# A change to a kernel

A Trainium2 kernel in raw Bass. Each change is traced through the code before it is run; then its result is given, and at the end why.

## The inputs

From the reference program:

~~~python
kernel_name = 'mk_adaln_ffn_d4_seqx_r8_c55d27'
~~~

The reference program's inputs, by name, type and shape:

~~~text
x: float32 [64, 32, 512]
itok_B_3_7: int32 [64]
itok_B_2_6: int32 [64]
itok_Bx16_0_63: int32 [64, 16]
itok_B_207_1644: int32 [64]
itok_B_0_30: int32 [64]
L0_cond_weight: float32 [8, 512, 512]
L0_ffn_gate_w: float32 [512, 8]
L0_ffn_up_w: float32 [512, 1024]
L0_ffn_down_w: float32 [1024, 512]
L0_ffn_fc1_w: float32 [512, 256]
L0_ffn_fc2_w: float32 [256, 512]
L0_ffn_expert_w: float32 [256, 256]
L0_ffn_ln_gamma: float32 [512]
L0_ffn_ln_beta: float32 [512]
L1_cond_W_gate: float32 [1376, 512]
L1_cond_W_up: float32 [1376, 512]
L1_cond_W_down: float32 [512, 1376]
L1_cond_A_gate: float32 [1, 16, 16, 512]
L1_cond_B_gate: float32 [1, 16, 1376, 16]
L1_cond_A_up: float32 [1, 16, 16, 512]
L1_cond_B_up: float32 [1, 16, 1376, 16]
L1_cond_A_down: float32 [1, 16, 16, 1376]
L1_cond_B_down: float32 [1, 16, 512, 16]
L1_ffn_W_base: float32 [512, 512]
L1_ffn_b_base: float32 [512]
L1_ffn_W_gate: float32 [8, 512]
L1_ffn_W_thr: float32 [1, 512]
L1_ffn_b_thr: float32 [1]
L1_ffn_A: float32 [8, 16, 512]
L1_ffn_B: float32 [8, 512, 16]
L2_cond_Wq: float32 [4096, 512]
L2_cond_Wk: float32 [1024, 512]
L2_cond_Wv: float32 [1024, 512]
L2_cond_Wo: float32 [512, 4096]
L2_cond_q_norm_w: float32 [128]
L2_cond_k_norm_w: float32 [128]
L2_cond_k_cache: float32 [64, 32, 8, 128]
L2_cond_v_cache: float32 [64, 32, 8, 128]
L2_ffn_W_base: float32 [512, 512]
L2_ffn_b_base: float32 [512]
L2_ffn_W_router: float32 [8, 512]
L2_ffn_A: float32 [8, 16, 512]
L2_ffn_B: float32 [8, 512, 16]
L3_cond_weights: float32 [32, 32, 32]
L3_ffn_W: float32 [512, 512]
L3_ffn_bias: float32 [512]
L3_ffn_A: float32 [16, 16, 512]
L3_ffn_Bf: float32 [16, 512, 16]
L3_ffn_coeffs: float32 [16]
L3_ffn_scales: float32 [16]
~~~

## The kernel

This version passes the check below. Parts that the changes do not touch are left out, as marked.

~~~python
from contextlib import ExitStack
import itertools
import numpy as np
import concourse.bass as bass
from concourse import mybir
F32 = mybir.dt.float32
F32R = mybir.dt.float32r
I32 = mybir.dt.int32
U32 = mybir.dt.uint32
ALU = mybir.AluOpType
ACT = mybir.ActivationFunctionType
AX = mybir.AxisListType.X
P = 128
NT = 16
NB = 64
D = 512
FT = 11
SCALE = 1.0 / float(np.sqrt(128))
S_ = slice(None)
class Stage:
    def __init__(self, nc, name):
        self.nc, self.name = nc, name
        self.mem, self.marks = ExitStack(), ExitStack()
        self.sems = []
    def sb(self, name, shape, dt=F32):
        return self.mem.enter_context(self.nc.sbuf_tensor(f"{self.name}_{name}", shape, dt))
    def ps(self, name, shape):
        return self.mem.enter_context(self.nc.psum_tensor(f"{self.name}_{name}", shape, F32))
    def pair(self, name, shape):
        return self.sb(name + "H", shape, F32R), self.sb(name + "L", shape, F32R)
    def sem(self, name):
        s = self.marks.enter_context(self.nc.semaphore(f"{self.name}_{name}"))
        self.sems.append(s)
        return s
    def slots(self, name, n, shape, dt=F32, each=1, sems=None, bufs=None):
        return Slots(self, name, n, shape, dt, each, sems, bufs)
    def const(self, name, shape, dt=F32):
        return self.sb(name, shape, dt), self.sem(name)
    def clear(self, sp):
        for s in self.sems:
            sp.sem_clear(s)
class Slots:
    def __init__(self, st, name, n, shape, dt, each, sems, bufs):
        self.n, self.each = n, each
        self.bufs = bufs or [st.sb(f"{name}{i}", shape, dt) for i in range(n)]
        self.sems = sems or [st.sem(f"{name}{i}") for i in range(n)]
    def __getitem__(self, k):
        return self.bufs[k % self.n]
    def sem(self, k):
        return self.sems[k % self.n]
    def at(self, k, part=None):
        return 16 * (self.each * (k // self.n) + (part or self.each))
    def landed(self, k, part=None):
        return self.sem(k), self.at(k, part)
class Chain:
    def __init__(self, sem):
        self.sem, self.n = sem, 0
    def mark(self):
        self.n += 1
        return self.sem, 1
    def last(self):
        return self.sem, self.n
class Weights:
    def __init__(self, st, n, cols, tiles, name="stage", pooled=True, own=0, bufs=None, sems=None):
        self.tiles, self.pooled, self.own = tiles, pooled, own
        self.raw = st.slots(name, n, [P, cols], bufs=bufs, sems=sems)
# ... lines 67 to 86 left out
    def fetch(self, sp, k):
        if k >= self.raw.n:
            self.ready(sp, k - self.raw.n)
        sp.dma_start(self.view(k), self.tiles[k][2]).then_inc(self.raw.sem(k), 16)
# ... lines 91 to 94 left out
        h, l, _ = self.tiles[k]
        e.wait_ge(self.hi, k + 1)
        e.tensor_tensor(l, self.view(k), h.bitcast(F32), ALU.subtract).then_inc(self.lo_g if self.by_pool(k) else self.lo_v, 1)
class Front:
    def __init__(self, st, src, ident, ahead, dst, banks, sems=None, name="front", first=0, bufs=None):
        self.src, self.ident, self.dst, self.first = src, ident, dst, first
        self.nat = st.slots(name + "_nat", ahead, [P, D], sems=sems, bufs=bufs)
        self.ps = [b[:, :].rearrange("p (a n) -> p a n", a=4) for b in banks]
        self.turned, self.hi, self.lo = st.sem(name + "_turned"), st.sem(name + "_hi"), st.sem(name + "_lo")
    def fetch(self, sp, t):
        z = t - self.first
# ... lines 106 to 116 stand in the diff
        if z >= 2:
            pe.wait_ge(self.lo, z - 1)
        for k in range(4):
            i = pe.transpose(self.ps[t % 2][:, k, :], self.nat[z][:, k * P:(k + 1) * P], self.ident[:, :])
        i.then_inc(self.turned, 1)
    def high(self, act, t):
        act.wait_ge(self.turned, t - self.first + 1)
# ... lines 124 to 137 left out
    for _ in range(n):
# ... lines 139 to 141 left out
def fetch_base(sp, S, A, kind, k):
    sp.dma_start(S["quarters"][k].rearrange("p (a n) -> p a n", a=1), rows_of(A[f"base{kind}"], k, 1)).then_inc(S["base_in"][kind][k], 16)
def rows_of(ap, k0, kn):
    return ap.rearrange("(k p) o -> p k o", p=P)[:, k0:k0 + kn, :]
def row_bc(ap, n):
    return ap.rearrange("(a n) -> a n", a=1).broadcast_to([P, n])
def l0_cond(nc, A, S):
    st = Stage(nc, "l0c")
    NG = NB // 4 + 6
    NL = 4 * NG
    xs = st.sb("xs", [P, 4, 2048])
    W = st.pair("w", [P, 4, 8, D])
# ... lines 154 to 171 stand in the diff
    w_hi, w_lo = st.sem("w_hi"), st.sem("w_lo")
    step, placed, tab_mm, tabled = (st.sem(n) for n in ("step", "placed", "tab_mm", "tabled"))
    x_hi, x_lo, mm, copied = st.sem("x_hi"), st.sem("x_lo"), st.sem("mm"), st.sem("copied")
    ident, ident_in = S["ident"]
    early = [S["ring"][:, 1024 * k:1024 * k + 1024] for k in range(3)]
# ... lines 177 to 180 left out
    with nc.Block() as block:
        @block.sync
        def _(sp):
            def matrices(qs):
                for q in qs:
                    k, a = q // 4, 2 * (q % 4)
                    sp.dma_start(w_tile(W[1], q).bitcast(F32),
                                 A["w0t"][a:a + 2, k * P:(k + 1) * P, :].rearrange("a p n -> p a n")).then_inc(w_in[q], 16)
            matrices(range(4))
# ... lines 190 to 210 stand in the diff
            def high(s):
                if s >= NG:
                    return
                if s >= NX:
                    act.wait_ge(mm, s - NX + 1)
                if s % 2 == 0:
                    act.reg_load(r[0:min(8, NL - 4 * s)], src[0:1, 4 * s:min(4 * s + 8, NL)])
                for j in range(4):
                    v = act.snap(r[4 * (s % 2) + j], min_val=0, max_val=NB - 1)
                    act.activation(lane(xm[s % NX][0], j), xs[:, :, bass.ds(v * 32, 32)], ACT.Copy).then_inc(x_hi, 1)
# ... lines 221 to 225 left out
            act.wait_ge(tabled, 1)
# ... lines 227 to 234 left out
            for k in range(3):
                act.wait_ge(S["up_in"][k], 16)
                act.activation(S["up_high"][:, k, :], early[k], ACT.Copy).then_inc(S["up_hi"], 1)
        @block.vector
        def _(dve):
            r = [dve.alloc_register(f"dvelane{m}") for m in range(8)]
            steps = Chain(step)
            def low(s):
# ... lines 243 to 246 left out
                for j in range(4):
# ... lines 248 to 250 left out
                    dve.tensor_tensor(l, xs[:, :, bass.ds(v * 32, 32)], h.bitcast(F32), ALU.subtract).then_inc(x_lo, 1)
# ... lines 252 to 255 left out
            def evict(s):
# ... lines 257 to 259 left out
                dve.tensor_copy(y[s][:, :], banks[s % 8][:, :]).then_inc(copied, 1)
            for z in (idr_in, idc_in, iota_in, icol_in):
                dve.wait_ge(z, 16)
            dve.tensor_copy(row[:, 0:NB], idr[:, :]).then_inc(*steps.mark())
            dve.tensor_copy(val[:, 1:2], idc[:, :]).then_inc(*steps.mark())
            dve.wait_ge(*steps.last())
            dve.scalar_tensor_tensor(row[:, 0:NB], row[:, 0:NB], 64.0, iota[:, 0:NB], ALU.mult, ALU.add).then_inc(*steps.mark())
            dve.scalar_tensor_tensor(val[:, 3:4], val[:, 1:2], 64.0, icol[:, :], ALU.mult, ALU.add).then_inc(*steps.mark())
            dve.wait_ge(*steps.last())
            dve.tensor_scalar(row[:, 0:NB], row[:, 0:NB], val[:, 3:4], None, ALU.is_lt).then_inc(*steps.mark())
            dve.wait_ge(*steps.last())
            dve.reduce_sum(val[:, 4:5], row[:, 0:NB], AX).then_inc(*steps.mark())
            dve.wait_ge(*steps.last())
# ... lines 273 to 285 stand in the diff
                low(s)
            for k in range(1, 4):
                weights(k)
            low(8)
            for s in range(NG):
                evict(s)
                low(s + NX)
# ... lines 293 to 304 stand in the diff
                return [pe.snap(r[m], min_val=0, max_val=7) * D for m in range(n)]
            def group(s, k, passes, first=False, last=False):
                at = own[s % 8] + k * 8 * D
                for m in passes:
                    a, z = xm[s % NX][m == 1], W[m == 2]
                    i = pe.matmul(banks[s % 8][:, :], a[:, k, :], z[:, :, :, :].rearrange("p k a n -> p (k a n)")[:, bass.ds(at, D)],
                                  start=first and m == passes[0], stop=last and m == passes[-1])
# ... lines 312 to 318 left out
            for s in range(8):
                pe.wait_ge(x_lo, 4 * s + 4)
# ... lines 321 to 330 left out
            for s in range(8, NG):
                pe.wait_ge(x_lo, 4 * s + 4)
                pe.wait_ge(copied, s - 7)
# ... lines 334 to 341 left out
class Lead:
    def __init__(self, S, mem):
        def tile(name, shape, dt=F32R):
            return mem.enter_context(S["nc"].sbuf_tensor("lead_" + name, shape, dt))
        ring = S["ring"]
        tile("ring_room", [P, 3072], F32)
        tile("upH_room", [P, 4, 1024])
        self.up = [S["up_high"], tile("upL", [P, 4, 1024])]
        self.fc1 = [tile("fc1" + q, [P, 4, 256]) for q in "HL"]
        self.mix = tile("mix", [P, 3072])
        self.y0 = tile("y0", [P, 2 * 4 * D])
        self.ring = [ring[:, 1024 * i:1024 * i + 1024] for i in range(3)]
        self.rows = ring[:, 0:2 * FT * P].rearrange("p (m n) -> p m n", m=2)
        self.bm, self.ids = tile("bm", [P, 256], F32), tile("ids", [1, NB], I32)
        self.banks = [mem.enter_context(S["nc"].psum_tensor(f"bank{i}", [P, D], F32)) for i in range(8)]
# ... lines 357 to 362 left out
        self.nat = [self.mix[:, 2048 + 512 * i:2560 + 512 * i].bitcast(F32) for i in range(2)]
# ... lines 364 to 371 left out
def l0_ffn(nc, A, S, before):
    st = Stage(nc, "l0f")
    ident, ident_in = S["ident"]
    lead = S["lead"]
    up, fc1 = lead.up, lead.fc1
# ... lines 377 to 380 left out
    rows = st.sb("rows", [P, P])
# ... lines 382 to 386 left out
    gam, gam_in = st.const("gam", [P, D])
    bet, bet_in = st.const("bet", [P, D])
    def part(pair, name, k0, kn):
        return *sl(pair, S_, slice(k0, k0 + kn), S_), rows_of(A[name], k0, kn)
    w = Weights(st, 3, 1024, [part(up, "up", k, 1) for k in range(4)] +
                [part(ex, "exT", 0, 2), part(fc2, "fc2", 0, 2), part(fc1, "fc1", 0, 4),
                 (gw[:, :, 0:8], gw[:, :, 8:16], rows_of(A["gw"], 0, 4))] +
# ... lines 394 to 400 stand in the diff
                            for f in (2, 3, 0, 1) for m, n in enumerate(("wgT", "wuT"))] +
                 [(lead.aw[:, 8 * m:8 * m + 4, h], lead.aw[:, 8 * m + 4:8 * m + 8, h], rows_of(A[n], 0, 4)[:, :, h])
                  for m, n in enumerate(("agT", "auT")) for h in halves], name="stage2", pooled=False, bufs=front.nat.bufs[2:4])
    tokens = Front(st, S["x1"], ident, 2, lambda t: sl(fc1, S_, S_, slice(t * P, (t + 1) * P)), lead.banks[6:8],
                   name="tokens", bufs=front.nat.bufs[0:2])
    ids1_in, bm_in, stacked = st.sem("ids1_in"), st.sem("bm_in"), st.sem("stacked")
    rb, sh = S["quarters"][0:2], S["quarters"][2:4]
    xr = st.slots("xr", 3, [P, D], each=2)
# ... lines 409 to 413 left out
        st.sem(n) for n in ("fc_mm", "lat_hi", "lat_lo", "gate_mm", "rows_set", "row_copied", "row_turned", "logit", "top", "pair_sum"))
# ... lines 415 to 418 left out
    before_y, y_uses = S["y0_stores"]
    def extra(m):
        return {1: range(4, 8), 2: (8,), 3: (9,), 4: (10,), 5: (11,)}.get(m, ())
# ... lines 422 to 444 left out
            pe.wait_ge(summed, 4 * cb + t + 1)
    def bank(cb, i):
        return pw[(22 * cb + i) % 6]
# ... lines 448 to 453 stand in the diff
                if tt < NT:
                    if tt >= 3:
                        sp.wait_ge(*xr.landed(tt - 3, 2))
                    sp.dma_start(xr[tt][:, :], A["x"][tt * P:(tt + 1) * P, :]).then_inc(xr.sem(tt), 16)
            def lead_in(tt):
                if tt == 9:
                    sp.wait_ge(front.turned, NT)
# ... lines 461 to 464 left out
                if tt == 10:
                    w.ready_to(sp, 11)
                    sp.wait_ge(ids1_in, 16)
                    r8 = [sp.alloc_register(f"rows{m}") for m in range(8)]
                    sp.reg_load(r8, lead.ids[0:1, 0:8])
                    for j in range(8):
                        stack_row(sp, A, lead.rows, S["rows_in"][0], r8, j)
                        if j % 2:
                            w2.fetch(sp, 2 + j // 2)
# ... lines 474 to 483 stand in the diff
            x_tile(1)
            sp.dma_start(lead.ids[:, :], A["ids1"].rearrange("(a n) -> a n", a=1)).then_inc(ids1_in, 16)
            sp.dma_start(lead.bm[:, :], A["bmask"]).then_inc(bm_in, 16)
# ... lines 487 to 492 stand in the diff
                    v = sp.snap(r[j], min_val=0, max_val=31)
                    sp.dma_start(wg[32 * j:32 * j + 32, tt, :],
                                 A["w3"][bass.ds(v, 1), :, :].rearrange("a p n -> (a p) n")).then_inc(wg_in, 16)
# ... lines 496 to 499 left out
                lead_in(tt)
            sp.wait_ge(bm_in, 16)
        @block.gpsimd
# ... lines 503 to 523 stand in the diff
                if tt == NT - 1:
                    continue
                pool.wait_ge(normed, tt + 1)
                pool.tensor_tensor(h[:, :], h[:, :], gam[:, :], ALU.mult).then_inc(scaled, 1)
                pool.wait_ge(scaled, tt + 1)
                pool.tensor_tensor(h[:, :], h[:, :], bet[:, :], ALU.add).then_inc(shifted, 1)
        @block.scalar
        def _(act):
# ... lines 532 to 534 left out
            for cb in range(4):
                for m in range(8):
# ... lines 537 to 545 left out
                    if cb == 0:
                        for k in extra(m):
                            w.high(act, k)
                        if m >= 6:
                            z = m - 6
                            act.wait_ge(ex_mm, z + 1)
                            act.activation(exf[0][:, z, :], front.ps[z][:, :, :].rearrange("p a n -> p (a n)"), ACT.Copy).then_inc(ex_hi, 1)
# ... lines 553 to 568 left out
                for t in range(4):
                    act.activation(rows[32 * t:32 * t + 16, :], bank(cb, 10)[0:16, t * P:(t + 1) * P], ACT.Copy).then_inc(row_copied, 1)
# ... lines 571 to 587 left out
        def _(dve):
            def lead_stack():
# ... lines 590 to 594 left out
                for j in range(8):
                    v = dve.snap(r[j], min_val=0, max_val=15)
                    dve.tensor_copy(lead.ast[:, :, 16 * j:16 * j + 16], lead.aw[:, :, bass.ds(v * 16, 16)]).then_inc(stacked, 1)
# ... lines 598 to 603 left out
            for cb in range(4):
                for m in range(8):
# ... lines 606 to 608 left out
                    dve.scalar_tensor_tensor(r, bank(cb, m)[:, :], 0.0, r, ALU.max, ALU.mult).then_inc(squared, 1)
                    dve.wait_ge(h_hi, i + 1)
                    low_part(dve, sl(hT, S_, m, S_), r).then_inc(h_lo, 1)
                    if cb == 0:
# ... lines 613 to 615 left out
                        if m >= 6:
                            z = m - 6
                            dve.wait_ge(ex_hi, z + 1)
                            low_part(dve, sl(exf, S_, z, S_), front.ps[z][:, :, :].rearrange("p a n -> p (a n)")).then_inc(ex_lo, 1)
# ... lines 620 to 635 left out
                for t in range(4):
# ... lines 637 to 654 left out
                    dve.scalar_tensor_tensor(h, bank(cb, 12 + 3 * t)[:, :], s[:, 8:9], h, ALU.mult, ALU.add).then_inc(summed, 1)
# ... lines 656 to 662 left out
                    dve.tensor_scalar(h, h, s[:, 16:17], s[:, 19:20], ALU.subtract, ALU.mult).then_inc(normed, 1)
                    if tt == NT - 1:
# ... lines 665 to 667 left out
                        dve.tensor_tensor(h, h, gam[:, :], ALU.mult).then_inc(scaled, 1)
# ... lines 669 to 674 left out
        def _(pe):
# ... lines 676 to 678 left out
            for cb in range(4):
                y = yT[cb % 2]
                pe.wait_ge(front.lo, 4 * cb + 4)
                if cb == 0:
                    w.ready_to(pe, 3)
                for m in range(8):
                    bank_free(pe, 22 * cb + m)
                    mm3(pe, bank(cb, m)[:, :], [(sl(up, S_, k, slice(m * P, (m + 1) * P)), sl(y, S_, k, S_)) for k in range(4)]).then_inc(up_mm, 1)
# ... lines 687 to 743 left out
def l1_up(nc, A, S, before):
    st = Stage(nc, "l1u")
    ident, _ = S["ident"]
    C, NC = 256, 8
    lead = S["lead"]
# ... lines 749 to 762 left out
                pooled=False, bufs=S["quarters"] + [st.sb("stage4", [P, D])])
    def base_at(f):
        return 2 * f - 8
    front = Front(st, S["x1"], ident, 2, lambda t: sl(xT[t // 2 % 2], S_, S_, slice(t % 2 * P, (t % 2 + 1) * P)),
# ... lines 767 to 769 left out
    steps = [(c, f) for c in range(NC) for f in range(FT)]
# ... lines 771 to 961 left out
def l1_down(nc, A, S, before):
    st = Stage(nc, "l1d")
# ... lines 964 to 981 left out
    w = Weights(st, 4, None, [t for z in zip(base_tiles, lora_tiles) for t in z] +
                [(*sl(ahead.gates, S_, slice(k, k + 2), S_), rows_of(A[ahead.src], k, 2)) for k in (0, 2)], pooled=False,
                bufs=S["quarters"][0:2] + [st.sb(f"stage{i}", [P, D]) for i in (2, 3)], sems=S["wd_in"])
    a_hi, a_lo, a_used = (st.sem(n) for n in ("a_hi", "a_lo", "a_used"))
    stacked, t_mm, masked, t_hi, t_lo = (st.sem(n) for n in ("stacked", "t_mm", "masked", "t_hi", "t_lo"))
    b_hi, b_lo, out_mm, copied, copied_v, last_in = (st.sem(n) for n in ("b_hi", "b_lo", "out_mm", "copied", "copied_v", "last_in"))
# ... lines 988 to 999 left out
    with nc.Block() as block:
# ... lines 1001 to 1011 left out
            def fetch(cb, ks):
                for k in ks:
                    i = FT * cb + k
                    if k == (0 if cb else 2):
                        for n in range(2 * FT * cb + 18, 2 * FT * cb + 22):
                            sp.wait_ge(*before_a.landed(n))
                    if i >= 4:
                        sp.wait_ge(a_lo, i - 3)
                    sp.dma_start(raw[i][:, :], S["act"][k * P:(k + 1) * P, cb * D:(cb + 1) * D]).then_inc(raw.sem(i), 16)
# ... lines 1021 to 1075 left out
        def _(act):
# ... lines 1077 to 1087 left out
            def rows(cb):
# ... lines 1089 to 1182 left out
        def _(pe):
# ... lines 1184 to 1191 left out
            def outer(cb):
                pe.wait_ge(t_lo, 2 * cb + 2)
                pe.wait_ge(b_lo, 2 * cb + 2)
                for n in range(4):
                    for q in range(2):
                        last = mm3(pe, bank(cb, n)[:, cs[q]], [(sl(bd[q], S_, slice(n * P, (n + 1) * P)), sl(td, S_, cs[q]))],
                                   start=False, stop=q == 1)
                    last.then_inc(out_mm, 1)
            for cb in range(4):
# ... lines 1201 to 1218 left out
                for k in range(FT):
                    for q in range(2):
                        last = inner(cb, q, k)
# ... lines 1222 to 1235 left out
        self.slots, self.last = slots, last
    def landed(self, n):
        return (self.last, 16) if n == NT - 1 else self.slots.landed(n)
class Rope:
    def __init__(self, st, A, S):
        self.A, self.out = A, S["tabs"]
        self.posi, self.posi_in = st.const("posi", [P, NT], I32)
        self.pcol, self.pcol_in = st.const("pcol", [P, 1])
# ... lines 1244 to 1249 left out
    def fetch(self, sp):
        sp.dma_start(self.posi[:, :], self.A["seqcol"]).then_inc(self.posi_in, 16)
        sp.dma_start(self.pcol[:, :], self.A["pcol"]).then_inc(self.pcol_in, 16)
        sp.dma_start(self.invf[:, :], self.A["invf"]).then_inc(self.invf_in, 16)
        for n, (w, w_in) in zip("qk", self.ws):
            sp.dma_start(w[:, :], row_bc(self.A[f"{n}norm"], P)).then_inc(w_in, 16)
# ... lines 1256 to 1304 left out
def token_parts(S):
    home = S["cache"][:, :, :, :].rearrange("p (t a) z n -> p t z a n", z=2, a=4)
# ... lines 1307 to 1309 left out
        self.A, self.x, self.ident = A, S["x2"], S["ident"][0]
        self.tabs, self.src, self.stores = S["rope"], S["tabs"], S["tabs_stores"]
# ... lines 1312 to 1316 left out
        self.nat = st.slots("x2nat", 2, [P, D])
        self.xT = token_parts(S)
        self.turned, self.hi, self.lo = st.sem("x2_turned"), st.sem("x2_hi"), st.sem("x2_lo")
    def fetch(self, sp):
        for i in (14, 15):
            sp.wait_ge(*self.stores.landed(i))
        for j, t in enumerate(self.tabs):
            for z in range(2):
                sp.dma_start(t[:, z, :, :].rearrange("p t d -> p (t d)"), self.src[j, z]).then_inc(self.come[j], 16)
# ... lines 1326 to 1364 left out
        self.src = f"gc{kind}"
# ... lines 1366 to 1372 left out
        self.A, self.w = A, w
# ... lines 1374 to 1379 left out
    def fetch(self, sp):
        sp.dma_start(self.jm[:, :], self.A["jmask"]).then_inc(self.jm_in, 16)
# ... lines 1382 to 1403 left out
class Fold:
    def __init__(self, st, A, S):
        self.A, self.src = A, S["x3"]
        self.base, self.xn, self.xh, self.sides, self.mixed = S["base3"], S["xn"], S["xh"], S["sides"], S["mixed"]
        self.whole, self.whole_in = st.const("whole", [P, 4, D])
# ... lines 1409 to 1416 left out
        self.x_hi, self.x_lo = st.sem("x3_hi"), st.sem("x3_lo")
    def fetch(self, sp):
        A = self.A
        sp.dma_start(self.cf[:, :], A["coef"]).then_inc(self.cf_in, 16)
        sp.dma_start(self.sc[:, :], A["scal"]).then_inc(self.sc_in, 16)
        sp.dma_start(self.araw[:, :, :], rows_of(A["a3n"], 0, 2)).then_inc(self.a_in, 16)
        sp.dma_start(self.braw[:, :, :], rows_of(A["bt3"], 0, 2)).then_inc(self.b_in, 16)
# ... lines 1424 to 1484 left out
    def last(self, pe):
        pe.wait_ge(self.x_lo, 2)
        for t in range(2):
            pe.wait_ge(self.folded, 2 * t + 2)
            mix(pe, self.mixed[t], self.xh[t], self.sides, t)
def moe(nc, A, S, before, kind, Beside):
    st = Stage(nc, f"moe{kind}")
    beside = Beside(st, A, S)
    G = 10 if kind == 1 else 8
    src, dst = ("x1", "x2") if kind == 1 else ("x2", "x3")
    ident, _ = S["ident"]
    room = S["cache"][:, :, :, :].rearrange("p a z n -> p (a z n)")
# ... lines 1497 to 1517 left out
    w = Weights(st, 5, None, [(*sl(base, S_, slice(k, k + 1), S_), rows_of(A[f"base{kind}"], k, 1)) for k in range(4)] +
                [(*sl(bt, S_, S_, S_), A[f"bt{kind}"].unsqueeze(1))], pooled=False,
                bufs=S["quarters"] + [st.sb("stage4", [P, D])], sems=S["base_in"][kind])
# ... lines 1521 to 1528 left out
    turned, h_hi, h_lo, out_mm, biased, added = (st.sem(n) for n in ("turned", "h_hi", "h_lo", "out_mm", "biased", "added"))
# ... lines 1530 to 1534 left out
            def fetch(tt):
                if tt < NT:
                    if tt == 3 or tt % 4 == 0:
                        for n in range(tt // 4 * 4, tt // 4 * 4 + 4):
                            sp.wait_ge(*before_d.landed(n))
                    if tt >= 9:
                        sp.wait_ge(d_lo, tt - 8)
                    sp.dma_start(dr[tt - 3][:, :, :], rows_of(S["d"], 0, 4)[:, :, tt * P:(tt + 1) * P]).then_inc(dr.sem(tt - 3), 16)
# ... lines 1543 to 1765 left out
def l2_qkv(nc, A, S, before):
    st = Stage(nc, "l2q")
    ident, _ = S["ident"]
# ... lines 1769 to 1776 left out
    seqi, seq, tabx, pr, rows = S["lookup"]
# ... lines 1778 to 1782 left out
    nat = st.slots("nat", 2, [P, D])
# ... lines 1784 to 1792 left out
    half_set, x_turned, x_hi, x_lo = (st.sem(n) for n in ("half_set", "x_turned", "x_hi", "x_lo"))
    qkv_mm, q_copied, v_copied, squared, turned_by = (st.sem(n) for n in ("qkv_mm", "q_copied", "v_copied", "squared", "rotated"))
    summed, varied, rooted, cosed, joined, scaled = (st.sem(n) for n in ("summed", "varied", "rooted", "cosed", "joined", "scaled"))
    turned, o_hi, o_lo = (st.sem(n) for n in ("turned", "o_hi", "o_lo"))
    st0, st0_in = S["stage"]
    before_x = S["x2_stores"]
    steps = [(hg, tt) for hg in range(8) for tt in range(NT)]
# ... lines 1800 to 1881 left out
        def _(pool):
            for k in range(10, 16):
                pool.wait_ge(*before_x.landed(k))
            pool.memset(half[:, :], -0.5).then_inc(half_set, 1)
            pool.wait_ge(half_set, 1)
            for j in (1, 3):
                pool.wait_ge(tabs_in[j], 32)
            lo, hi = slice(0, 64), slice(64, P)
            for n, (hg, tt) in enumerate(steps):
                k = 4 * hg + 4 + finish.get(tt, -1)
                if hg < 7 and tt in finish and w.by_pool(k):
                    w.low(pool, k)
                q, r, f = qs[n % 2], rot[n % 2], r5[n % 3]
                pool.wait_ge(q_copied, n + 1)
                if n >= 2:
                    pool.wait_ge(joined, n - 1)
                for hs, sn in ((slice(0, 4), sin_q), (slice(4, 5), sin_k)):
                    for y, (a, z) in enumerate(((lo, hi), (hi, lo))):
                        pool.tensor_tensor(r[:, hs, a], q[:, hs, z], sn[:, y, tt, :].unsqueeze(1).broadcast_to([P, hs.stop - hs.start, 64]),
                                           ALU.mult).then_inc(turned_by, 1)
                pool.wait_ge(varied, n + 1)
                pool.tensor_tensor(f[:, 10:15], f[:, 5:10], half[:, :], ALU.pow).then_inc(rooted, 1)
# ... lines 1904 to 2080 left out
def l2_attn(nc, A, S, before):
    st = Stage(nc, "l2a")
# ... lines 2083 to 2088 left out
    ident, _ = S["ident"]
# ... lines 2090 to 2094 left out
    _, seq, _, _, rows = S["lookup"]
# ... lines 2096 to 2116 left out
    turned, new_turned, t_copied, new_copied, pv_mm, o_copied = (
        st.sem(n) for n in ("turned", "new_turned", "t_copied", "new_copied", "pv_mm", "o_copied"))
# ... lines 2119 to 2173 left out
            def fetch(g):
                half, b = divmod(g, NB)
                if b % 4 == 0:
                    if g:
                        sp.wait_ge(keyed, g)
                    sp.dma_start(kn0.rearrange("p h z x -> p h (z x)").bitcast(F32), S["kn"][half, b // 4]).then_inc(kr.sem(g // 4), 16)
                if g >= 2:
                    sp.wait_ge(score_mm, 4 * (g - 1))
                sp.dma_start(Qr[g][:, :, :, :].rearrange("p h z x -> p h (z x)").bitcast(F32), S["qT"][half, b]).then_inc(Qr.sem(g), 16)
# ... lines 2183 to 2429 left out
        self.ao, self.sems = S["ao"], sems
        self.bufs = [S["nc"].alloc_sbuf_tensor_at(f"part{i}", [P, 4096], F32, offset=S["cache_at"] + 16384 * i)[:, :] for i in range(4)]
# ... lines 2432 to 2435 left out
        self.number = {k: q for q, k in enumerate(self.keys)}
    def fetch(self, sp, q):
        p, h, n = self.keys[q]
        c = (1, 0, 5, 3, 4, 2, 6)[p]
        sp.dma_start(self.bufs[q % 4].rearrange("p (k x) -> p k x", k=8),
                     self.ao[h, 8 * n:8 * n + 8, :, c].rearrange("k p j x -> p k (j x)")).then_inc(self.sems[q % 4], 16)
    def landed(self, q):
        return self.sems[q % 4], 16 * (q // 4 + 1)
# ... lines 2444 to 2447 left out
        self.sems = sems
    def landed(self, i):
        cb, m = divmod(i, 4)
        return self.sems[m // 2][cb // 2], 16
def l2_out(nc, A, S, before):
    st = Stage(nc, "l2o")
    o = [st.sb(f"o{h}", [P, 2, 2, 16, 2, 32]) for h in (1, 0)][::-1]
    ident, _ = S["ident"]
    ahead, parts = S["ahead"], S["parts"]
    st0 = S["stage"][0]
    w = Weights(st, 2, None, [(*ahead.gates, rows_of(A[ahead.src], 0, 4))], pooled=False,
                bufs=[st0[:, 8 * i:8 * i + 8, :].rearrange("p a n -> p (a n)") for i in range(2)])
    blocks = Blocks(st, A, S, w)
    head = nc.alloc_sbuf_tensor_at("wr_head", [P, 3072], F32, offset=S["head_at"])
    early = st0[:, :, :].rearrange("p (k a) n -> p k (a n)", k=8)
# ... lines 2463 to 2472 left out
        st.sem(n) for n in ("x_copied", "y_copied", "x_added", "y_added", "joined", "finished"))
# ... lines 2474 to 2479 left out
    steps = []
# ... lines 2481 to 2498 left out
        p, k, _ = steps[s]
# ... lines 2500 to 2514 left out
    def banks(n):
# ... lines 2516 to 2594 left out
        def _(pool):
            combine(pool, uses - 1)
            for s, (p, k, ns) in enumerate(steps):
                if sums_of[p]:
                    r = raw_of(s)
                    pool.wait_ge(raw_in[(s - 8) % NA], landings[s])
                    if p == 2:
                        pool.tensor_tensor(r[:, 0, :], r[:, 0, :], r[:, 1, :], ALU.add).then_inc(raw_summed, 1)
                        pool.wait_ge(raw_summed, sums_at[s] + 1)
                        pool.tensor_tensor(r[:, 0, :], r[:, 0, :], r[:, 2, :], ALU.subtract).then_inc(raw_summed, 1)
                    if p == 3:
                        pool.tensor_tensor(r[:, 0, :], r[:, 0, :], r[:, 1, :], ALU.add).then_inc(raw_summed, 1)
                    if p == 4:
                        pool.tensor_tensor(r[:, 0, :], r[:, 1, :], r[:, 0, :], ALU.subtract).then_inc(raw_summed, 1)
                    if p == 5:
                        pool.tensor_tensor(r[:, 0, :], r[:, 0, :], r[:, 1, :], ALU.subtract).then_inc(raw_summed, 1)
# ... lines 2611 to 2703 left out
        def _(pe):
            keep_busy(pe, Y[3][:, 0:P], ident[:, :], 14)
            for s, (p, k, ns) in enumerate(steps):
                pe.wait_ge(w_lo, s + 1)
                for z, n in enumerate(ns):
                    t = tile_at[s] + z
                    pe.wait_ge(b_lo, t + 1)
                    for m in range(2):
                        if k == 0:
                            at = 2 * n + m + 1
                            if p == 2:
                                pe.wait_ge(x_copied, at)
                            if p == 3:
                                pe.wait_ge(y_added, at)
                            if p == 4:
                                pe.wait_ge(x_added, at)
                            if p == 5:
                                pe.wait_ge(y_copied, at)
                            if p == 6:
                                pe.wait_ge(x_added, 4 + at)
                        i = mm3(pe, chain[p][2 * n + m][:, :], [(sl(wp[s % 4], S_, slice(m * P, m * P + P)), sl(bp[t % 6], S_, S_))],
                                start=k == 0, stop=k == 15)
                i.then_inc(out_mm, 1)
# ... lines 2727 to 2730 left out
def l3(nc, A, S, before):
    st = Stage(nc, "l3")
# ... lines 2733 to 2739 left out
    x_hi, x_lo, biased, c_mm, c_half, c_sum, c_hi, c_lo, out_mm, added = (
        st.sem(n) for n in ("x_hi", "x_lo", "biased", "c_mm", "c_half", "c_sum", "c_hi", "c_lo", "out_mm", "added"))
    before_x = S["x3_stores"]
    with nc.Block() as block:
        @block.sync
        def _(sp):
            def tokens(tt):
                if NF <= tt < NT:
                    if tt >= NX:
                        sp.wait_ge(*xn.landed(tt - NX, 2))
                    sp.wait_ge(*before_x.landed(tt))
                    sp.dma_start(xn[tt][:, :], S["x3"][tt * P:(tt + 1) * P, :]).then_inc(xn.sem(tt), 16)
            tokens(3)
            sp.dma_start(bias[:, :], row_bc(A["b3"], D)).then_inc(bias_in, 16)
            for tt in range(4, 6):
                tokens(tt)
            for tt in range(NT):
                tokens(tt + 6)
                sp.wait_ge(added, tt + 1)
                sp.dma_start(S["x4"][tt * P:(tt + 1) * P, :], xn[tt][:, :]).then_inc(xn.sem(tt), 16)
                if tt == NT - 5:
                    before.clear(sp)
            for tt in range(NT - NX, NT):
                sp.wait_ge(*xn.landed(tt, 2))
        @block.gpsimd
        def _(pool):
            pool.wait_ge(bias_in, 16)
            for tt in range(NT):
                if tt >= NF:
                    pool.wait_ge(x_lo, tt - NF + 1)
                pool.tensor_tensor(xn[tt][:, :], xn[tt][:, :], bias[:, :], ALU.add).then_inc(biased, 1)
# ... lines 2771 to 2802 left out
        def _(dve):
            def tokens(tt):
                if tt < NT:
                    dve.wait_ge(x_hi, tt - NF + 1)
                    low_part(dve, sl(xh[tt % 4], S_, S_), xn[tt][:, :]).then_inc(x_lo, 1)
            def total(tt):
                if tt < NT:
                    dve.wait_ge(c_half, tt + 1)
                    dve.tensor_tensor(cs[tt % 3][:, :, :], cs[tt % 3][:, :, :], halves_of(pc[tt % 3])[0], ALU.add).then_inc(c_sum, 1)
            def mixed(tt):
                if tt < NT:
                    dve.wait_ge(c_hi, tt + 1)
                    low_part(dve, sl(cT[tt % 3], S_, S_, S_), cs[tt % 3][:, :, :]).then_inc(c_lo, 1)
            total(0)
            total(1)
            mixed(0)
            mixed(1)
            tokens(3)
            total(2)
            for tt in range(NT):
                mixed(tt + 2)
                tokens(tt + 4)
                dve.wait_ge(out_mm, tt + 1)
                dve.wait_ge(biased, tt + 1)
                dve.tensor_tensor(xn[tt][:, :], xn[tt][:, :], po[tt % 2][:, :], ALU.add).then_inc(added, 1)
                total(tt + 3)
        @block.tensor
        def _(pe):
            def mixed(tt):
                if tt < NT:
                    if tt >= NF:
                        pe.wait_ge(x_lo, tt - NF + 1)
                    if tt >= 3:
                        pe.wait_ge(c_sum, tt - 2)
                    mix(pe, pc[tt % 3], xh[tt % 4], sides, tt).then_inc(c_mm, 1)
            mixed(2)
            for tt in range(NT):
                if tt >= 2:
                    pe.wait_ge(added, tt - 1)
                pe.wait_ge(c_lo, tt + 1)
                mm3(pe, po[tt % 2][:, :], [(sl(cT[tt % 3], S_, k, S_), sl(base, S_, k, S_)) for k in range(4)]).then_inc(out_mm, 1)
                mixed(tt + 3)
    st.mem.close()
    before.marks.close()
    st.marks.close()
# ... lines 2848 to 2854 stand in the diff
    S["kn"] = dram("s_kn", (2, NT, P, 4, 2 * P))
    S["tabs"] = dram("s_tabs", (4, 2, P, 1024))
    S["vn"] = dram("s_vn", (2048, 1024))
    S["wo_sum"] = dram("s_wo_sum", (16, P, 256))
    S["ao"] = dram("s_ao", (2, NB // 4, P, 7, 2, 256))
    S["x4"] = out
    for n in ("x1", "x2", "x3"):
        S[n] = dram("s_" + n, (2048, D))
# ... lines 2863 to 2871 stand in the diff
        S["quarters"] = [S["stage"][0][:, 4 * i:4 * i + 4, :].rearrange("p a n -> p (a n)") for i in range(4)]
        S["wd_in"], S["act_in"] = ([outer.enter_context(nc.semaphore(f"s_{n}{i}")) for i in range(4)] for n in ("wd", "act"))
        S["wo_in"] = outer.enter_context(nc.semaphore("s_wo"))
        S["base_in"] = {kind: [outer.enter_context(nc.semaphore(f"s_base{kind}{i}")) for i in range(5)] for kind in (1, 2)}
        S["up_in"] = [outer.enter_context(nc.semaphore(f"up_in{i}")) for i in range(3)]
        S["up_hi"] = outer.enter_context(nc.semaphore("up_hi"))
        S["ring"] = nc.alloc_sbuf_tensor_at("lead_ring", [P, 3072], F32, offset=nc.sbuf_base)
        S["up_high"] = nc.alloc_sbuf_tensor_at("lead_upH", [P, 4, 1024], F32R, offset=nc.sbuf_base + 12288)
        st = l0_cond(nc, A, S)
        with ExitStack() as early:
            S["nc"], S["rows_in"] = nc, [outer.enter_context(nc.semaphore(f"rows_in{i}")) for i in range(2)]
# ... lines 2883 to 2888 left out
        st = l1_down(nc, A, S, st)
        S["cache_at"] = nc.sbuf_base
        S["cache"] = stage.enter_context(nc.sbuf_tensor("cache", [P, NB, 2, P], F32R))
        S["lookup"] = [stage.enter_context(nc.sbuf_tensor(n, shape, dt)) for n, shape, dt in (
# ... lines 2893 to 2895 left out
        S["iota"] = (nc.alloc_sbuf_tensor_at("keypos", [P, 17 * 32], F32, offset=S["head_at"] + 8192), outer.enter_context(nc.semaphore("s_iota")))
        S["keyed"] = outer.enter_context(nc.semaphore("s_keyed"))
        for i, n in enumerate(("q0", "kn0")):
            S[n] = (S["head"][:, 1024 * i:1024 * i + 1024].rearrange("p (h z x) -> p h z x", h=4, z=2),
                    outer.enter_context(nc.semaphore(f"s_{n}")))
        with ExitStack() as mid:
            S["rope"] = [mid.enter_context(nc.sbuf_tensor(n, [P, 2, NT, 64], F32)) for n in ("cosq", "sinq", "cosk", "sink")]
            S["wq_raw"] = [mid.enter_context(nc.sbuf_tensor(f"wqraw{i}", [P, 768], F32)) for i in range(3)]
            S["wq_in"] = [outer.enter_context(nc.semaphore(f"wq_in{i}")) for i in range(3)]
            S["wq_marks"] = [outer.enter_context(nc.semaphore(f"wq_{n}")) for n in ("hi", "lo")]
            st = moe(nc, A, S, st, 1, Tables)
            st = l2_qkv(nc, A, S, st)
        S["parts"] = Parts(S, [outer.enter_context(nc.semaphore(f"parts_in{i}")) for i in range(4)])
        st = l2_attn(nc, A, S, st)
        S["ahead"] = Ahead(S["keys"][:, :, :, :].rearrange("p a z n -> p (a z n)"), 2)
        with stage, ExitStack() as mid:
# ... lines 2912 to 2914 left out
            room = S["cache"][:, :, :, :].rearrange("p a z n -> p (a z n)")
# ... lines 2916 to 2918 left out
            S["xn"] = Slots(None, "xn", 8, None, None, 2, [outer.enter_context(nc.semaphore(f"s_xn{i}")) for i in range(8)],
                            [mid.enter_context(nc.sbuf_tensor(f"xn{i}", [P, D], F32)) for i in range(8)])
# ... lines 2921 to 2923 left out
def kernel(**inputs):
# ... lines 2925 to 2937 left out
    padc = lambda a: np.pad(a, ((0, 0), (0, FT * P - a.shape[1])))
    padr = lambda a: np.pad(a, ((0, FT * P - a.shape[0]), (0, 0)))
    up_ = {n: inputs["L1_cond_" + n] for n in ("W_gate", "W_up", "W_down", "A_gate", "B_gate", "A_up", "B_up", "A_down", "B_down")}
    catB = lambda a: a.transpose(0, 2, 1).reshape(-1, a.shape[1])
# ... lines 2942 to 2949 stand in the diff
        "wgT": tiled(padc(up_["W_gate"].T)), "wuT": tiled(padc(up_["W_up"].T)), "wdT": c(padr(up_["W_down"].T)),
        "agT": c(up_["A_gate"][0].reshape(256, D).T), "auT": c(up_["A_up"][0].reshape(256, D).T),
        "adT": c(padr(up_["A_down"][0].reshape(256, -1).T)),
        "bgT": c(padc(catB(up_["B_gate"][0]))), "buT": c(padc(catB(up_["B_up"][0]))), "bdT": c(catB(up_["B_down"][0])),
        "base1": c(inputs["L1_ffn_W_base"].T), "b1": c(inputs["L1_ffn_b_base"]), "bthr": c(inputs["L1_ffn_b_thr"]),
        "gc1": c(np.concatenate([inputs["L1_ffn_W_gate"].T, inputs["L1_ffn_W_thr"].T, z1,
                                 inputs["L1_ffn_A"].reshape(P, D).T], axis=1)),
# ... lines 2957 to 2990 left out
    A = {n: nc.dram_tensor("in_" + n, a.shape, mybir.dt.from_np(a.dtype), kind="ExternalInput").ap()
         for n, a in arrays.items()}
# ... lines 2993 to 2996 left out
~~~

## The check

Each version is built for the chip and then run in the instruction-level simulator with its race detector on. The run must end, and the outputs must be finite and agree with the reference within bounds. A version can fail by a data race, a semaphore race, a deadlock, NaN or inf, wrong values, a read of memory that it has not written, or a refusal by the build. The simulator fills memory that was never written with NaN and refuses most reads of bytes that still belong to an earlier tile. The race detector takes semaphore waits and drains, with what follows from them, as order. Queue order serves between TensorE's matmuls and transposes, except in the row-tile case below; on another engine it does not order a compute instruction's write after an earlier compute instruction's read, whatever the distance. It also counts as data races, when nothing orders them, two engines on one PSUM bank and 32-partition quadrant, reads included; two matmuls from different row tiles of one tiling mode into one bank and quadrant; and two Pool instructions in which different Q7 cores both read or both write the same 16 partitions, the cores being counted from each operand's start partition. A wait on an engine's compute instruction covers its earlier compute instructions. Most reads of SBUF or PSUM bytes last written under another tensor's name are refused, padding included.

## Change 1, to the kernel above

~~~diff
--- before.py
+++ after.py
@@ -106,11 +106,6 @@
         if z >= self.nat.n:
             sp.wait_ge(self.turned, z - self.nat.n + 1)
         sp.dma_start(self.nat[z][:, :], self.src[t * P:(t + 1) * P, :]).then_inc(self.nat.sem(z), 16)
-    def gather(self, pool, t, rows):
-        if t >= self.nat.n:
-            pool.wait_ge(self.turned, t - self.nat.n + 1)
-        pool.indirect_dma_start(self.nat[t][:, :], None, self.src,
-                                bass.IndirectOffsetOnAxis(ap=rows[:, t:t + 1], axis=0)).then_inc(self.nat.sem(t), 16)
     def turn(self, pe, t):
         z = t - self.first
         pe.wait_ge(*self.nat.landed(z))
@@ -154,18 +149,18 @@
     NX = 9
     xm = [st.pair(f"xm{i}", [P, 4, P]) for i in range(NX)]
     room = S["stage"][0]
-    y = st.slots("y", 2, None, bufs=S["quarters"][0:2])
+    y = st.slots("y", 2, None, bufs=S["quarters"][0:2], sems=S["scattered"])
     idr, idr_in = st.const("idr", [NB, NB], I32)
     idc, idc_in = st.const("idc", [NB, 1], I32)
     iota, iota_in = room[0:NB, 9, 0:NL], st.sem("iota")
     icol, icol_in = st.const("icol", [NB, 1])
     row = room[0:NB, 8, 0:NL]
     val = st.sb("val", [NB, 8])
-    m4, m4_in = room[0:NB, 10, :], st.sem("m4")
-    m16, m16_in = st.const("m16", [NB, NT])
+    m4, m4_in = room[0:NB, 12:16, :], st.sem("m4")
+    home, spare, spare_in = room[:, 11, 0:NG], room[:, 11, 64:64 + NG], st.sem("spare_in")
     pcol, pcol_in = st.const("pcol", [P, 1])
     src, mat = (st.sb(n, [1, NL], I32) for n in ("src", "mat"))
-    lanes = S["lanes"]
+    rows = st.sb("rows", [P, NG], I32)
     banks = [st.ps(f"ps{i}", [P, D]) for i in range(8)]
     x_in = [st.sem(f"x_in{k}") for k in range(4)]
     w_in = [st.sem(f"w_in{q}") for q in range(16)]
@@ -190,21 +185,24 @@
             for k in range(4):
                 sp.dma_start(xs[:, k, :], A["xT"][k * P:(k + 1) * P, :]).then_inc(x_in[k], 16)
             matrices(range(4, 16))
+            sp.wait_ge(x_lo, 4 * NG)
+            for k in range(3):
+                sp.dma_start(early[k].unsqueeze(1), rows_of(A["up"], k, 1)).then_inc(S["up_in"][k], 16)
+        @block.gpsimd
+        def _(pool):
+            pool.wait_ge(tabled, 3)
             for s in range(NG):
-                sp.wait_ge(copied, s + 1)
-                sp.dma_start(S["y0"][s * P:(s + 1) * P, :], y[s][:, :]).then_inc(y.sem(s), 16)
-                if s == NG - 7:
-                    sp.wait_ge(x_lo, 4 * NG)
-                    for k in range(3):
-                        sp.dma_start(early[k].unsqueeze(1), rows_of(A["up"], k, 1)).then_inc(S["up_in"][k], 16)
+                pool.wait_ge(copied, s + 1)
+                pool.indirect_dma_start(S["y0"], bass.IndirectOffsetOnAxis(ap=rows[:, s:s + 1], axis=0),
+                                        y[s][:, :], None).then_inc(y.sem(s), 16)
         @block.scalar
         def _(act):
             act.dma_start(idr[:, :], A["ids0"].rearrange("(a n) -> a n", a=1).broadcast_to([NB, NB])).then_inc(idr_in, 16)
             act.dma_start(idc[:, :], A["ids0"].rearrange("(n a) -> n a", a=1)).then_inc(idc_in, 16)
             act.dma_start(iota[:, :], A["iota544"][0:NB, 0:NL]).then_inc(iota_in, 16)
             act.dma_start(icol[:, :], A["icol"][0:NB, :]).then_inc(icol_in, 16)
-            act.dma_start(m4[:, :], A["m4"]).then_inc(m4_in, 16)
-            act.dma_start(m16[:, :], A["m16"]).then_inc(m16_in, 16)
+            act.dma_start(m4[:, :, :], A["m4"].rearrange("n (j p) -> n j p", j=4)).then_inc(m4_in, 16)
+            act.dma_start(spare, A["spare"]).then_inc(spare_in, 16)
             act.dma_start(pcol[:, :], A["pcol"]).then_inc(pcol_in, 16)
             act.dma_start(ident[:, :], A["ident"]).then_inc(ident_in, 16)
             r = [act.alloc_register(f"actlane{m}") for m in range(8)]
@@ -273,13 +271,17 @@
             dve.scalar_tensor_tensor(val[:, 5:6], val[:, 1:2], 3.0, val[:, 4:5], ALU.mult, ALU.add).then_inc(*steps.mark())
             dve.wait_ge(*steps.last())
             dve.tensor_scalar(row[:, :], iota[:, :], val[:, 5:6], None, ALU.is_equal).then_inc(placed, 1)
-            dve.wait_ge(m4_in, 16)
-            dve.tensor_scalar(m4[:, :], m4[:, :], val[:, 5:6], None, ALU.mult).then_inc(placed, 1)
             dve.wait_ge(tab_mm, 1)
             dve.tensor_copy(src[:, :], banks[7][0:1, 0:NL]).then_inc(tabled, 1)
             dve.reduce_max(mat[:, 0:NG], banks[7][0:1, P:P + NL].rearrange("p (s j) -> p s j", j=4), AX).then_inc(tabled, 1)
+            number = banks[7][:, 256:256 + NG]
+            dve.wait_ge(spare_in, 16)
+            dve.scalar_tensor_tensor(home, number, 0.0, spare, ALU.is_equal, ALU.mult).then_inc(*steps.mark())
+            dve.wait_ge(*steps.last())
+            dve.scalar_tensor_tensor(home, number, -1.0, home, ALU.add, ALU.add).then_inc(*steps.mark())
+            dve.wait_ge(*steps.last())
             dve.wait_ge(pcol_in, 16)
-            dve.tensor_scalar(lanes[:, :], banks[7][:, 256:256 + NT], 32.0, pcol[:, 0:1], ALU.mult, ALU.add).then_inc(tabled, 1)
+            dve.tensor_scalar(rows[:, :], home, 32.0, pcol[:, 0:1], ALU.mult, ALU.add).then_inc(tabled, 1)
             weights(0)
             dve.wait_ge(tabled, 1)
             for s in range(8):
@@ -293,12 +295,14 @@
         @block.tensor
         def _(pe):
             r = [pe.alloc_register(f"l0id{m}") for m in range(8)]
-            pe.wait_ge(placed, 2)
+            pe.wait_ge(placed, 1)
             pe.wait_ge(icol_in, 16)
-            pe.wait_ge(m16_in, 16)
             pe.matmul(banks[7][:, 0:NL], icol[:, 0:1].broadcast_to([NB, P]), row[:, :], start=True, stop=True)
             pe.matmul(banks[7][:, P:P + NL], val[:, 1:2].broadcast_to([NB, P]), row[:, :], start=True, stop=True)
-            pe.matmul(banks[7][:, 256:256 + NT], m4[:, :], m16[:, :], start=True, stop=True).then_inc(tab_mm, 1)
+            pe.wait_ge(m4_in, 16)
+            for j in range(4):
+                i = pe.matmul(banks[7][:, 256:256 + NG], m4[:, j, :], row.rearrange("n (s j) -> n j s", j=4)[:, j, :], start=j == 0, stop=j == 3)
+            i.then_inc(tab_mm, 1)
             pe.wait_ge(tabled, 3)
             def matrices(s0, n):
                 pe.reg_load(r[0:n], mat[0:1, s0:s0 + n])
@@ -394,7 +398,7 @@
                 [part(down, "down", 2 * k, 2) for k in range(4)], own=3, bufs=lead.ring, sems=S["up_in"])
     w.hi = S["up_hi"]
     front = Front(st, S["y0"], ident, 4, lambda t: sl(yT[t // 4 % 2], S_, S_, slice(t % 4 * P, (t % 4 + 1) * P)),
-                  lead.banks[6:8], S["gather_in"])
+                  lead.banks[6:8])
     pw = lead.banks[0:6]
     halves = (slice(0, P), slice(P, 256))
     w2 = Weights(st, 2, D, [(*lead.base[f][m], A[n][f].rearrange("p (k n) -> p k n", k=4))
@@ -448,6 +452,10 @@
     with nc.Block() as block:
         @block.sync
         def _(sp):
+            for k in range(y_uses - 2, y_uses):
+                sp.wait_ge(*before_y.landed(k))
+            for t in range(4):
+                front.fetch(sp, t)
             w.fetch(sp, 3)
             sp.dma_start(subj[:, :], A["ids3"].rearrange("(a n) -> a n", a=1)).then_inc(subj_in, 16)
             def x_tile(tt):
@@ -474,10 +482,11 @@
                 if tt == 11:
                     for k in range(6, 12):
                         w2.fetch(sp, k)
-            sp.wait_ge(*front.nat.landed(3))
-            for m in range(8):
-                for k in extra(m):
-                    w.fetch(sp, k)
+            w.fetch(sp, 4)
+            for t in range(4, 8):
+                front.fetch(sp, t)
+            for k in range(5, 12):
+                w.fetch(sp, k)
             sp.dma_start(gam[:, :], row_bc(A["gamma"], D)).then_inc(gam_in, 16)
             sp.dma_start(bet[:, :], row_bc(A["beta"], D)).then_inc(bet_in, 16)
             x_tile(0)
@@ -487,6 +496,9 @@
             sp.wait_ge(subj_in, 16)
             r = [sp.alloc_register(f"subj{m}") for m in range(4)]
             for tt in range(NT):
+                if tt in (0, 4):
+                    for t in range(8 + tt, 12 + tt):
+                        front.fetch(sp, t)
                 x_tile(tt + 2)
                 sp.reg_load(r, subj[0:1, 4 * tt:4 * tt + 4])
                 for j in range(4):
@@ -503,21 +515,12 @@
         def _(pool):
             pool.memset(half[:, 0:1], -0.5).then_inc(half_set, 1)
             pool.memset(rows[:, :], 0.0).then_inc(rows_set, 1)
-            for k in range(y_uses - 2, y_uses):
-                pool.wait_ge(*before_y.landed(k))
-            for t in range(4):
-                front.gather(pool, t, S["lanes"])
-            for t in range(4, 8):
-                front.gather(pool, t, S["lanes"])
             for k in (5, 8, 11):
                 w.low(pool, k)
             pool.wait_ge(half_set, 1)
             pool.wait_ge(gam_in, 16)
             pool.wait_ge(bet_in, 16)
             for tt in range(NT):
-                if tt in (0, 4):
-                    for t in range(8 + tt, 12 + tt):
-                        front.gather(pool, t, S["lanes"])
                 s, h = sm[tt % 8], sh[tt % 2]
                 pool.wait_ge(varied, tt + 1)
                 pool.tensor_tensor(s[:, 19:20], s[:, 18:19], half[:, 0:1], ALU.pow).then_inc(rooted, 1)
@@ -2848,7 +2851,7 @@
 def build(nc, A, out):
     def dram(name, shape, dt=F32):
         return nc.dram_tensor(name, shape, dt, kind="Internal").ap()
-    S = {"y0": dram("s_y0", (P * (NB // 4 + 6), D))}
+    S = {"y0": dram("s_y0", (32 * (2 * NB + 24), D))}
     S["act"] = dram("s_act", (FT * P, 2048))
     S["d"] = dram("s_d", (D, 2048))
     S["qT"] = dram("s_qT", (2, NB, P, 4, 2 * P))
@@ -2863,9 +2866,8 @@
     outer = ExitStack()
     with outer:
         S["wg"] = (outer.enter_context(nc.sbuf_tensor("wg", [P, NT, 32], F32)), outer.enter_context(nc.semaphore("wgs")))
-        S["gather_in"] = [outer.enter_context(nc.semaphore(f"gather_in{i}")) for i in range(4)]
+        S["scattered"] = [outer.enter_context(nc.semaphore(f"scattered{i}")) for i in range(2)]
         S["values_in"] = [outer.enter_context(nc.semaphore(f"values_in{i}")) for i in range(2)]
-        S["lanes"] = outer.enter_context(nc.sbuf_tensor("lanes", [P, NT], I32))
         S["ident"] = (outer.enter_context(nc.sbuf_tensor("ident", [P, P], F32)), outer.enter_context(nc.semaphore("s_ident")))
         S["stage"] = (outer.enter_context(nc.sbuf_tensor("stage", [P, 16, P], F32)),
                       [outer.enter_context(nc.semaphore(f"s_stage{i}")) for i in range(4)])
@@ -2942,8 +2944,9 @@
     z1 = np.zeros((D, 1), np.float32)
     tiled = lambda a: c(a.reshape(4, P, FT, P).transpose(2, 1, 0, 3).reshape(FT, P, D))
     arrays.update({
-        "m4": (np.arange(NB)[:, None] % 4 == np.arange(P)[None, :] // 32).astype(np.float32),
-        "m16": (np.arange(NB)[:, None] // 4 == np.arange(NT)[None, :]).astype(np.float32),
+        "m4": ((np.arange(NB)[:, None, None] + 1) * (np.arange(4)[None, :, None] == np.arange(P)[None, None, :] // 32))
+        .astype(np.float32).reshape(NB, 4 * P),
+        "spare": (65 + 4 * np.arange(NB // 4 + 6)[None, :] + np.arange(P)[:, None] // 32).astype(np.float32),
         "ids1": c(inputs["itok_B_2_6"]),
         "bmask": np.where(np.arange(P)[:, None] // 16 == np.arange(256)[None, :] // 32, 0.5, 0.0).astype(np.float32),
         "iota8": c(np.broadcast_to(np.arange(8, dtype=np.float32), (P, 8))),
~~~

### Trace

**Step 1. The hunks.**
- `Front.gather` is removed.
- l0c: `y` takes semaphores `S["scattered"]`. `m4` becomes [64,4,128] in stage rows 12:16, `m16` goes, `home` and `spare` share stage row 11, and `rows` is [128,22] int32.
- l0c sync: the linear stores to `y0` go, and the `up` prefetch waits only on `x_lo`. A Pool program scatters `y[s]` to `y0` by `rows`.
- l0c DVE/PE: `placed` counts 1, four accumulating matmuls write `banks[7][:, 256:278]`, and three DVE ops make `rows`.
- l0f: `front` gets its own semaphores. Its loads move from Pool gathers to plain loads on sync.
- build: `y0` grows to 32·152 rows, `gather_in` (4) becomes `scattered` (2), and `lanes` goes. New host arrays are `m4` and `spare`.

**Step 2. Do the indices mean the right rows?** NG = 64/4+6 = 22 and NL = 88. `m4[n,j,p]` is n+1 where p//32 == j. The rhs for j is `row` at columns j, 4+j, ..., 84+j. Hence `number[p,s]` is n+1 for the sample n at position 4s+p//32, and 0 if that position is empty.
- The next op gives home = (number==0)·spare. The one after gives number − 1 + home.
- Occupied: n. Empty: −1+65+4s+j = 64+4s+j.
- `rows` = 32·home + `pcol`. The old code addressed packed row 32·position + lane with the same `pcol`, so `pcol` must be p mod 32.

First trip, s=0, j=0, occupied by sample 5: rows 160..191. Middle trip, s=11, j=2, empty: block 64+46=110, rows 3520..3551. Last, s=21, j=3, empty: block 151, rows 4832..4863. The tensor has 32·(128+24)=4864 rows, so the largest index just fits.

**Step 3. Can a destination repeat?** Sample blocks lie in 0..63 and empty ones in 64..151, each naming its own s and j. Position is 3·id + rank, at most 21+63=84, so every sample falls inside 88 and each n appears once. Repeated rows would leave only one writer's data, by the Trainium skill's DMA page; none repeat here. `front.fetch` t reads rows 128t..128t+127, samples 4t..4t+3, the natural order the old gather produced. All 2048 of those rows are written.

**Step 4. PSUM bank 7.** `start=j == 0` clears the bank's written bits on the quadrants written, not data, as the Trainium skill's PSUM page states. The groups in columns 0:88 and 128:216 are finished, so nothing is lost. j=1..3 add onto bits set by j=0. DVE reads after `tab_mm`, incremented by the last matmul. PE refills the bank only after `tabled` 3. The last PSUM read, the second new op, is waited on through `steps` before the op that makes `tabled` 3. This ordering is sound.

**Step 5. Is `placed` 1 enough?** It comes from the op writing all 88 columns of `row`. `val[:, 1:2]` was finished and waited on much earlier. `m4` is now raw DMA data read only by PE, which waits `m4_in`. `icol_in` stays. Nothing PE reads lost its wait.

**Step 6. The new DVE ops.** Each has one PSUM input at most; outputs are SBUF fp32 or int32 and all shapes are [128,22]. `spare_in` and `pcol_in` are waited on. Between the writes and reads of `home` stands `dve.wait_ge(*steps.last())`. The integers are far below 2^24, so the conversion is exact.

**Step 7. Overlap in the stage buffer.** The `y` slots are rows 0:8; `row` is 8, iota 9, `home`/`spare` 11 in columns 0:22 and 64:86, and `m4` 12:16. No two meet. Space: `rows` adds 88 B per partition, while `m16` and `lanes` give back 64 B each; the peak in l0c does not rise.

**Step 8. The scatter's handshakes.** Pool waits `tabled` 3 (rows ready) and `copied` s+1. Argument order matches an output offset: `S["y0"]`, offset, `y[s]`, None. Each slot semaphore gets 16 per use. The reuse wait inside `evict` is left out. For s=20 and 21 the counts end at 176 each; l0f sync waits `landed(20)` and `landed(21)`, both 176, before reading `y0`. Since every increment on each semaphore is then in, all 22 scatters have landed.

**Step 9. Do scatters race each other in DRAM?** Scatter s and s+1 may be in flight together. Their actual rows are disjoint by step 3. A detector that took the whole of `y0` as written by each would see an overlap; the printed lines do not show such a treatment. This stays a residual risk.

**Step 10. Lifetime of `rows`.** It is freed at the end of l0c. Sync's loads in l0f follow the landed waits, and engine work on `front` follows those loads. The Pool memsets of `half` and `rows` come first without such a wait, on the engine that generates the descriptors from the indices. Their addresses cannot be formed from the printed lines. A small doubt remains.

**Step 11. The earlier `up` prefetch.** It writes the ring over `xs`. `x_lo` 88 means every low pass ended, each following its high pass on ACT. The removed `copied` wait protected only `y`, which sync no longer touches.

**Step 12. Deadlock on sync in l0f?** Fetches 0..3 need only the scatters. `w.fetch(3)` and `w.fetch(4)` need weights 0 and 1 split, independent of later tokens. Fetches 4..7 need `turned` 1..4, from the first four tiles. Weights 5..11 follow in the old order.
- Fetches 8..11 at tt=0 need `turned` 5..8. x tiles 0 and 1 are already issued. The old Pool program blocked on the same counts before its tt=0 work, so `turned` 8 cannot need a normalised tile.
- Fetches 12..15 at tt=4 need `turned` 9..12; x tiles up to 5 are issued and stores through tt=3 are past. Old Pool stood at the same place.

No cycle appears, though the PE turn placement is left out.

**Step 13. Removed waits and clears.** The `landed(3)` wait on sync goes. It followed Pool's wait on the `y` semaphores; sync now makes that wait itself, and `scattered` is outside `st.sems`. The nat semaphores now belong to l0f, whose DMAs PE waits on tile by tile. Later reuse of the nat buffers still follows `sp.wait_ge(front.turned, NT)`.

**Step 14. Weighing.** No certain fault was found. The riskiest new access is the indirect write of `y0`, closed for its readers by `sp.wait_ge(*before_y.landed(k))` and for its bounds by the 4864 rows. The forecast is a pass; a race report on overlapping scatters or on freed `rows` would be the likeliest failure.

Verdict before the run: it passes the check (chance of passing: 77 in 100).

### Result

The version passed the check.

## Why change 1 passed

A near version failed with a data race:

~~~text
RaceCondition: Single-core race (core 0)
WRITE(s_y0) without proper synchronization with prior op WRITE(s_y0) that updates l0c_y0 to 16, but this WRITE only waited on l0c_y0 >= 0. Both are SDMA packets (numbered per (queue, engine) ring, over the whole run, in the order their producers registered them): prior is packets on SWDGE queue 0 (qPoolDynamic) engines 0,8 (#0 on engine 0); current is packets on SWDGE queue 0 (qPoolDynamic) engines 0,8 (#1 on engine 0): the two DMAs spray these bytes over their engines differently (or the simulator does not know which engine moves which byte of one of them, as for a DMA transpose, or for engin [cut]
[cut]
~~~

From that version to this one (the hunks that bear on the fault; 3 others are left out):

~~~diff
--- before.py
+++ after.py
@@ -158,5 +158,5 @@
     val = st.sb("val", [NB, 8])
     m4, m4_in = room[0:NB, 12:16, :], st.sem("m4")
-    home = room[:, 11, 0:NG]
+    home, spare, spare_in = room[:, 11, 0:NG], room[:, 11, 64:64 + NG], st.sem("spare_in")
     pcol, pcol_in = st.const("pcol", [P, 1])
     src, mat = (st.sb(n, [1, NL], I32) for n in ("src", "mat"))
@@ -203,4 +203,5 @@
             act.dma_start(icol[:, :], A["icol"][0:NB, :]).then_inc(icol_in, 16)
             act.dma_start(m4[:, :, :], A["m4"].rearrange("n (j p) -> n j p", j=4)).then_inc(m4_in, 16)
+            act.dma_start(spare, A["spare"]).then_inc(spare_in, 16)
             act.dma_start(pcol[:, :], A["pcol"]).then_inc(pcol_in, 16)
             act.dma_start(ident[:, :], A["ident"]).then_inc(ident_in, 16)
@@ -275,5 +276,6 @@
             dve.reduce_max(mat[:, 0:NG], banks[7][0:1, P:P + NL].rearrange("p (s j) -> p s j", j=4), AX).then_inc(tabled, 1)
             number = banks[7][:, 256:256 + NG]
-            dve.tensor_scalar(home, number, 0.0, 65.0, ALU.is_equal, ALU.mult).then_inc(*steps.mark())
+            dve.wait_ge(spare_in, 16)
+            dve.scalar_tensor_tensor(home, number, 0.0, spare, ALU.is_equal, ALU.mult).then_inc(*steps.mark())
             dve.wait_ge(*steps.last())
             dve.scalar_tensor_tensor(home, number, -1.0, home, ALU.add, ALU.add).then_inc(*steps.mark())
@@ -2850,5 +2852,5 @@
     def dram(name, shape, dt=F32):
         return nc.dram_tensor(name, shape, dt, kind="Internal").ap()
-    S = {"y0": dram("s_y0", (P * (NB // 4 + 6), D))}
+    S = {"y0": dram("s_y0", (32 * (2 * NB + 24), D))}
     S["act"] = dram("s_act", (FT * P, 2048))
     S["d"] = dram("s_d", (D, 2048))
@@ -2945,4 +2947,5 @@
         "m4": ((np.arange(NB)[:, None, None] + 1) * (np.arange(4)[None, :, None] == np.arange(P)[None, None, :] // 32))
         .astype(np.float32).reshape(NB, 4 * P),
+        "spare": (65 + 4 * np.arange(NB // 4 + 6)[None, :] + np.arange(P)[:, None] // 32).astype(np.float32),
         "ids1": c(inputs["itok_B_2_6"]),
         "bmask": np.where(np.arange(P)[:, None] // 16 == np.arange(256)[None, :] // 32, 0.5, 0.0).astype(np.float32),
~~~

Two scatters into `S["y0"]` can be in flight together: Pool issues scatter s+1 after `copied`, with no wait on scatter s's completion. Only distinct destination rows keep them apart. Occupied positions write blocks 0 to 63, one per sample. Empty positions of two unordered scatters must not share a block, and there are 88 − 64 = 24 empty positions in all. `spare` gives 65+4s+j, so `dve.scalar_tensor_tensor(home, number, 0.0, spare, ALU.is_equal, ALU.mult)` and the following −1 make block 64+4s+j. The largest is 151, and its last row 4863 is the last of 4864.

The near version multiplied by the constant 65.0, so every empty position got block 64, rows 2048 to 2079. Its message names WRITE against WRITE on `s_y0`, with packets #0 and #1 on the Pool queue. That is likely an empty position in each of the first two scatters; the message gives no rows. The deciding rule is in the message, and the Trainium skill's DMA page agrees: two DMA writes to the same rows, with neither a completion wait nor an explicit drain between them, are unordered. That page also asks for unique scatter indices within one DMA, which the shared block broke too when one scatter held several empty positions. `front` reads only rows 0 to 2047, so on a chip the clash would likely spoil nothing; not run.

The trace in hindsight. The forecast was right. Step 3 decided it: sample blocks 0 to 63 and empty blocks 64 to 151 never meet, because each empty one carries its own s and j. Recounted, 64+87 = 151 and 32·152 = 4864 hold, as do 176 per slot semaphore and the `turned` counts of step 12. The result settles step 9: the detector did not treat each scatter as writing all of `y0`. In the simulator it also clears the freed `rows` of step 10 and the deadlock doubt of step 12. Step 8 left the slot-reuse wait to left-out lines in `evict`, and step 12 left the PE turn placement to unseen lines.

To carry over. When linear stores become indirect scatters that may overlap in flight, work out the destination of the padding entries as well as the real ones, and check that no two unordered scatters share a row and that the largest index fits the tensor.
